# A change to a kernel

A Trainium2 kernel in raw Bass. Each change is traced through the code before it is run; then its result is given, and at the end why.

## The inputs

From the reference program:

~~~python
kernel_name = 'mk_adj_seq_d1_adj_r2_db3cd1'
~~~

The reference program's inputs, by name, type and shape:

~~~text
x: float32 [4096, 256]
adj: int32 [4096, 4096]
L0_gnn_Wq: float32 [256, 256]
L0_gnn_bq: float32 [256]
L0_gnn_Wk: float32 [256, 256]
L0_gnn_bk: float32 [256]
L0_gnn_Wv: float32 [256, 256]
L0_gnn_bv: float32 [256]
L0_gnn_Wo: float32 [256, 256]
L0_gnn_bo: float32 [256]
L0_gnn_W1: float32 [1024, 256]
L0_gnn_b1: float32 [1024]
L0_gnn_W2: float32 [256, 1024]
L0_gnn_b2: float32 [256]
L0_gnn_ln1_g: float32 [256]
L0_gnn_ln1_b: float32 [256]
L0_gnn_ln2_g: float32 [256]
L0_gnn_ln2_b: float32 [256]
~~~

## The kernel

This version passes the check below. Parts that the changes do not touch are left out, as marked.

~~~python
# ... lines 1 to 13 stand in the diff
    GROUP = P // DK
    GROUPS = HEADS // GROUP
    STACK = 4
    K_HALF = (0, 1, 0, 1)
    Q_HALF = (0, 0, 1, 1)
    KB = D // P
    FB = FF // P
    TILES = N // P
    SUB = BANK // P
    BLOCKS = N // BANK
    SCALE = float(DK) ** -0.5
    MASKED = -1.0e9
    LOWEST = -3.0e38
    CHUNKS = N // BANK
    CONV = BANK
    CONVS = N // CONV
    PAIRED = 2
    EARLY = 2 * PAIRED
    WIDE = 2 * BANK
    PARTS = N // WIDE
    PASSES = PAIRED * PARTS
    UNITS = TILES * HEADS // PAIRED
    HALF_UNITS = UNITS // GROUPS
    EPS = 1e-5
    k_halves = nc.dram_tensor("k_halves", (2, D, N), fp32, kind="Internal").ap()
# ... lines 39 to 51 stand in the diff
        def bank(name):
            return stack.enter_context(nc.psum_tensor(name, [P, BANK], fp32))
        def sem(name):
            return stack.enter_context(nc.semaphore(name))
        return sb, bank, sem
    def token_block(a, b):
        return a[ds(b * BANK, BANK), :].rearrange("(s p) d -> p s d", p=P)
    whole = ExitStack()
    with whole:
        sb, bank, sem = allocators(whole)
        ident = sb("ident", [P, P])
        v_sb = sb("v_sb", [P, GROUP, TILES, DK])
# ... lines 64 to 72 stand in the diff
            b1_cols = sb("b1_cols", [P, FB])
        sb, bank, sem = allocators(whole)
        k_stack = [sb(f"k_stack{h}", [P, N], fp32r) for h in range(GROUP)]
        q_stack = [sb(f"q_stack{i}", [P, GROUP, P], fp32r) for i in range(2 * PAIRED)]
        mask = [sb(f"mask{i}", [P, N], bf16) for i in range(2 * PAIRED)]
# ... lines 78 to 88 left out
        masked = sem("masked")
        wts_in = sem("wts_in")
# ... lines 91 to 96 stand in the diff
                sp.dma_start(q_stack[buf][r * DK:(r + 1) * DK, :, :].bitcast(fp32), src).then_inc(q_in[buf], 16)
        def convert_tile(pool, t, after_part=None):
            tg, buf, pair, side = t % TILES, t % EARLY, t // PAIRED, t % PAIRED
# ... lines 100 to 109 left out
            for c in range(CONVS):
                pool.wait_ge(part[c % 2], 16 * (CONVS // 2) * (t - before) + 16 * (c // 2) + 16)
                if t >= EARLY:
                    pool.wait_ge(masked, scores_of(GROUP * (pair - 2) + GROUP - 1, c // 2, side))
# ... lines 114 to 119 left out
            nc.gpsimd.tensor_copy(mask[buf][:, ds(tg * P, P)], mask_diag[:, :]).then_inc(diag_step, 1)
            pool.wait_ge(diag_step, 3 * t + 3)
            pool.sem_inc(mask_ready, 1)
        def scores_of(u, k, s):
# ... lines 124 to 185 stand in the diff
                nc.gpsimd.memset(ident[:, :], 0.0).then_inc(ident_zeroed, 1)
                pool.wait_ge(ident_zeroed, 1)
                nc.gpsimd.affine_select(out=ident[:, :], in_=ident[:, :], compare_op=ALU.not_equal,
                                        fill=1.0, base=0, pattern=[[-1, P]],
                                        channel_multiplier=1).then_inc(ident_ready, 1)
                def load_part(t, c):
                    if CONVS * t + c >= 2:
                        pool.wait_ge(adj_used, CONVS * t + c - 1)
                    pool.dma_start(adj_part[c % 2][:, :],
                                   adj[t * P:(t + 1) * P, c * CONV:(c + 1) * CONV]).then_inc(early_adj_in[c % 2], 16)
                for c in range(2):
                    load_part(0, c)
                for t in range(PAIRED):
                    if t > 0:
                        pool.wait_ge(mask_ready, t)
                    pool.dma_start(adj_diag[:, :], adj[t * P:(t + 1) * P, t * P:(t + 1) * P]).then_inc(early_diag_in, 16)
                    def load_next(c, t=t):
                        if c + 2 < CONVS:
                            load_part(t, c + 2)
# ... lines 205 to 367 stand in the diff
            TURN_BANKS = 3
            BY_DVE = 2
# ... lines 370 to 376 stand in the diff
            row_sum = sb("row_sum", [P, PAIRED])
            inv_sum = sb("inv_sum", [P, PAIRED, GROUP])
# ... lines 379 to 384 stand in the diff
            k_in = [sem(f"k_in{h}") for h in range(GROUP)]
            v_in = [sem(f"v_in{h}") for h in range(GROUP)]
# ... lines 387 to 415 left out
            def _(sp):
                def load_k(h):
                    sp.wait_ge(scored, scores_of(HALF_UNITS - GROUP + h, PARTS - 1, PAIRED - 1))
                    rows = ds((GROUP + h) * DK, DK)
# ... lines 420 to 425 left out
                def load_tile(t):
                    tg, pair = t % TILES, t // PAIRED
# ... lines 428 to 432 left out
                    for c in range(CONVS):
                        sp.wait_ge(adj_used, CONVS * t + c - 1)
                        sp.dma_start(adj_part[c % 2][:, :],
                                     adj[ds(tg * P, P), c * CONV:(c + 1) * CONV]).then_inc(adj_in[c % 2], 16)
                def store_pair(pair):
                    g, row = divmod(pair, TILES // PAIRED)
                    sp.wait_ge(normed, pair + 1)
                    for s in range(PAIRED):
                        sp.dma_start(ctx_dram[ds((PAIRED * row + s) * P, P), g * P:(g + 1) * P],
                                     ctx_rows[:, s, :, :].rearrange("p h d -> p (h d)")).then_inc(ctx_stored, 16)
                TURN = TILES // PAIRED
# ... lines 444 to 449 stand in the diff
                        load_k(0)
                    if pair == TURN + 1:
                        load_v(2)
                        load_v(3)
                    load_tile(PAIRED * pair + 1)
                    if pair == TURN:
                        load_k(1)
                    store_pair(pair - 2)
                    if pair == TURN:
                        load_v(0)
                        load_k(2)
                        load_v(1)
# ... lines 462 to 471 stand in the diff
                for k, a in row_names.items():
                    sp.dma_start(rows_of[k][:, :], a.partition_broadcast(P)).then_inc(rows_in, 16)
                sp.wait_ge(scored, scores_of(UNITS - GROUP + 2, PARTS - 1, PAIRED - 1))
                for par in range(2):
                    sp.dma_start(x_in_sb[par][:, :, :], token_block(x, par)).then_inc(xr_in[par], 16)
                with nc.allow_non_contiguous_dma(reason="eight columns of biases"):
                    sp.dma_start(b1_cols[:, :], b1.rearrange("(f p) -> p f", p=P)).then_inc(rows_in, 16)
                store_pair(PAIRS_IN_ALL - 1)
                sp.wait_ge(ctx_stored, 16 * TILES * GROUPS)
            @block.gpsimd
            def _(pool):
                for t in range(PAIRED, GROUPS * TILES):
                    convert_tile(pool, t)
            @block.tensor
            def _(pe):
                def score(u, k, s):
# ... lines 488 to 493 stand in the diff
                        pe.wait_ge(q_in[pair_buf + s], 16 * STACK * (u // (2 * GROUP) + 1))
                    if u > 0 or k > 0:
                        pe.wait_ge(masked, scores_of(u, k, s) - PAIRED)
                    for c in range(2):
                        last = nc.tensor.matmul(score_ps[s][:, c * BANK:(c + 1) * BANK],
# ... lines 499 to 502 left out
                def turn(v, k, *fills):
                    if not there(v):
                        return
                    for f in fills:
# ... lines 507 to 510 left out
                        if n >= TURN_BANKS:
                            before, nth = divmod(n - TURN_BANKS, FILLS)
# ... lines 513 to 573 left out
            def _(act):
                def copy(v, k, *fills):
                    if not there(v):
# ... lines 577 to 582 stand in the diff
                        nc.scalar.activation(turned_sb[c][:, :, s, :],
                                             turn_ps[fill_number(v, k, f) % TURN_BANKS][:, :].rearrange(
                                                 "p (j n) -> p j n", j=SUB),
                                             ACT.Copy).then_inc(act_copied, 1)
                def exponent(u, half, s):
# ... lines 588 to 593 left out
                    cols = slice(start, start + 2 * WIDE)
                    nc.scalar.activation(exps[s][:, cols], exps[s][:, cols], ACT.Exp,
                                         bias=neg_max[:, b, s:s + 1], scale=1.0,
# ... lines 597 to 608 left out
            def _(dve):
# ... lines 610 to 612 left out
                def mask_scores(u, k, s):
# ... lines 614 to 618 left out
                    nc.vector.tensor_tensor_reduce(
                        out=exps[s][:, part_of(u, k)], in0=score_ps[s][:, :],
                        in1=mask[u // GROUP % 2 * PAIRED + s][:, k * WIDE:(k + 1) * WIDE],
                        scale=1.0, scalar=LOWEST, op0=ALU.add, op1=ALU.max,
# ... lines 623 to 630 left out
                def copy(v, k):
# ... lines 632 to 637 stand in the diff
                    nc.vector.tensor_copy(turned_sb[c][:, :, s, :],
                                          turn_ps[fill_number(v, k, BY_DVE) % TURN_BANKS][:, :].rearrange(
                                              "p (j n) -> p j n", j=SUB)).then_inc(dve_copied, 1)
                def add_sums(v):
# ... lines 642 to 644 left out
                    nc.vector.tensor_tensor(row_sum[:, :], half_sums[:, v % 2, 0, :],
                                            half_sums[:, v % 2, 1, :], ALU.add).then_inc(sum_found, 1)
# ... lines 647 to 668 left out
                for v in range(-2, UNITS + 1):
# ... lines 670 to 684 left out
                    normalize(v - 1)
# ... lines 686 to 694 stand in the diff
            hidden = sb("hidden", [P, FB, BANK])
            pre = [sb(f"pre{i}", [P, SUB, D]) for i in range(2)]
            stats = [sb(f"stats{i}", [P, SUB, 6]) for i in range(2)]
            mean_var = [sb(f"mean_var{i}", [P, SUB, 2]) for i in range(2)]
# ... lines 699 to 701 left out
            std_inv = [sb(f"std_inv{i}", [P, SUB]) for i in range(2)]
            newton = [sb(f"newton{i}", [P, SUB]) for i in range(2)]
            final = [sb(f"final{i}", [P, SUB, D]) for i in range(2)]
            turn_ps = [bank(f"c_turn_ps{i}") for i in range(2)]
# ... lines 706 to 713 stand in the diff
            h1_copied = sem("h1_copied")
# ... lines 715 to 722 left out
            std_ready = sem("std_ready")
# ... lines 724 to 730 stand in the diff
                def load(b, par):
                    sp.wait_ge(wo_read, 2 * b - 2)
                    sp.dma_start(ctx_in_sb[par][:, :, :], token_block(ctx_dram, b)).then_inc(ctx_in[par], 16)
                    sp.dma_start(x_in_sb[par][:, :, :], token_block(x, b)).then_inc(xr_in[par], 16)
# ... lines 735 to 741 stand in the diff
                for par in range(2):
                    store(BLOCKS - 2 + par, par)
                for par in range(2):
                    sp.wait_ge(out_stored[par], 16 * PAIRS)
# ... lines 746 to 749 left out
                return NORM * (2 * b + (1 if last_block else 2))
# ... lines 751 to 769 stand in the diff
                        if not first:
                            pe.wait_ge(wo_read, 2 * b)
                        for s in range(SUB):
# ... lines 773 to 775 left out
                def project(b):
                    pe.wait_ge(ctx_copied, 2 * b + 2)
                    for k in range(2):
                        for s in range(2):
                            for c in range(KB):
                                last = nc.tensor.matmul(wo_ps[k][:, s * D:(s + 1) * D],
                                                        ctx_t[:, c, (2 * k + s) * P:(2 * k + s + 1) * P],
                                                        wo_cols[:, c, :], start=(c == 0), stop=(c == KB - 1))
                        last.then_inc(wo_done, 1)
# ... lines 785 to 800 left out
                def down(b, first):
                    pe.wait_ge(up_read, FB * b + FB)
                    for k in range(2):
                        if not first:
                            pe.wait_ge(down_read, 2 * b)
                        for s in range(2):
                            for m in range(FB):
                                last = nc.tensor.matmul(down_ps[k][:, s * D:(s + 1) * D],
# ... lines 809 to 831 stand in the diff
                    up(b, par, first)
                    if not (first or last):
                        project(b + 1)
                    down(b, first)
                    if not last:
                        turn_h1(b + 1, 1 - par)
# ... lines 838 to 848 stand in the diff
                        if not first:
                            act.wait_ge(wo_done, 2 * b)
                        nc.scalar.activation(ctx_t[:, c, :], wo_ps[c][:, :], ACT.Copy).then_inc(ctx_copied, 1)
                def h1_copy(b, par, early):
                    for c in range(KB):
                        act.wait_ge(h1_turned, 2 * b + c + 1)
                        if not early:
                            act.wait_ge(up_done, FB * (b - 1))
                        nc.scalar.activation(h1_t[par][:, c, :], turn_ps[c][:, :], ACT.Copy).then_inc(h1_copied, 1)
# ... lines 858 to 873 stand in the diff
                def step(b, par, first, last):
                    if not (first or last):
                        ctx_copy(b + 1, False)
                    for m in range(FB):
                        if m == 2 and not first:
                            root(1, ln2_before(b - 1, False))
                        act.wait_ge(up_done, FB * b + m + 1)
                        if not first:
                            act.wait_ge(down_done, 2 * b)
                        nc.scalar.activation(hidden[:, m, :], up_ps[m % 2][:, :], ACT.Relu,
                                             bias=b1_cols[:, m:m + 1]).then_inc(up_read, 1)
# ... lines 885 to 890 left out
            def _(dve):
                def norm(w, b, done, which, matmuls, bias, bank, read, residual, gain, shift, to, end):
                    for k in range(2):
                        dve.wait_ge(matmuls, 2 * b + k + 1)
                        for s in range(2):
                            last = nc.vector.tensor_tensor(pre[w][:, 2 * k + s, :], bank[k][:, s * D:(s + 1) * D],
# ... lines 897 to 911 left out
                    for s in range(SUB):
                        last = nc.vector.scalar_tensor_tensor(
# ... lines 914 to 931 left out
                    for s in range(SUB):
                        last = nc.vector.scalar_tensor_tensor(
# ... lines 934 to 952 left out
                def step(b, par, first, last):
                    if not first:
                        ln2(b - 1, 1 - par, isinstance(b, int) and b < 3, False)
                    if not last:
# ... lines 957 to 963 stand in the diff
    import numpy as _np
    import concourse.bacc as _bacc
    from concourse import mybir as _mybir
    from concourse.bass_utils import run_bass_kernel_spmd as _run
# ... lines 968 to 974 stand in the diff
    build_gnn_layer(nc, *args, out)
    r = _run(nc, [arrays], core_ids=[0])
    return r.results[0]["out_h2"]
~~~

## The check

Each version is built for the chip and then run in the instruction-level simulator with its race detector on. The run must end, and the outputs must be finite and agree with the reference within bounds. A version can fail by a data race, a semaphore race, a deadlock, NaN or inf, wrong values, a read of memory that it has not written, or a refusal by the build. The simulator fills memory that was never written with NaN and refuses most reads of bytes that still belong to an earlier tile. The race detector takes semaphore waits and drains, with what follows from them, as order. Queue order serves between TensorE's matmuls and transposes, except in the row-tile case below; on another engine it does not order a compute instruction's write after an earlier compute instruction's read, whatever the distance. It also counts as data races, when nothing orders them, two engines on one PSUM bank and 32-partition quadrant, reads included; two matmuls from different row tiles of one tiling mode into one bank and quadrant; and two Pool instructions in which different Q7 cores both read or both write the same 16 partitions, the cores being counted from each operand's start partition. A wait on an engine's compute instruction covers its earlier compute instructions. Most reads of SBUF or PSUM bytes last written under another tensor's name are refused, padding included.

## Change 1, to the kernel above

~~~diff
--- before.py
+++ after.py
@@ -1,13 +1,13 @@
 import concourse.bass as bass
 from concourse import mybir
 from contextlib import ExitStack
-def build_gnn_layer(nc, x, adj, Wq, bq, Wk, bk, Wv, bv, Wo, bo, W1, b1, W2, b2,
+def build_gnn_layer(nc, x, x_cols_dram, adj, Wq, bq, Wk, bk, Wv, bv, Wo, bo, W1, b1, W2, b2,
                     ln1_g, ln1_b, ln2_g, ln2_b, out):
     fp32, fp32r, bf16, i32 = (mybir.dt.float32, mybir.dt.float32r, mybir.dt.bfloat16, mybir.dt.int32)
     ALU, ACT, AX = mybir.AluOpType, mybir.ActivationFunctionType, mybir.AxisListType
     ds = bass.ds
     N, D = x.shape
-    FF = W1.shape[0]
+    FF = W1.shape[1]
     P = 128
     BANK = 512
     HEADS, DK = 8, 32
@@ -39,13 +39,6 @@
     q_halves = nc.dram_tensor("q_halves", (2, D, N), fp32, kind="Internal").ap()
     v_late = nc.dram_tensor("v_late", (GROUP, P, TILES, DK), fp32, kind="Internal").ap()
     ctx_dram = nc.dram_tensor("ctx_rows", (N, D), fp32, kind="Internal").ap()
-    def expected(eng):
-        register = eng.alloc_register()
-        eng.reg_mov(register, 0)
-        return register
-    def wait_then_add(eng, semaphore, register, step):
-        eng.wait_ge(semaphore, register)
-        eng.reg_alu(register, register, step, ALU.add)
     def allocators(stack):
         def sb(name, shape, dt=fp32):
             return stack.enter_context(nc.sbuf_tensor(name, shape, dt))
@@ -64,9 +57,9 @@
         row_names = {"bo": bo, "b2": b2, "g1": ln1_g, "s1": ln1_b, "g2": ln2_g, "s2": ln2_b}
         with ExitStack() as shared:
             sb, _, _ = allocators(shared)
-            w1_rows = sb("w1_rows", [P, FB, D])
-            w2_rows = sb("w2_rows", [P, KB, FF])
-            wo_rows = sb("wo_rows", [P, KB, D])
+            wo_cols = sb("wo_cols", [P, KB, D])
+            w1_cols = sb("w1_cols", [P, KB, FF])
+            w2_cols = sb("w2_cols", [P, FB, D])
             rows_of = {k: sb(f"row_{k}", [P, D]) for k in row_names}
             ctx_in_sb = [sb(f"ctx_in_sb{i}", [P, SUB, D]) for i in range(2)]
             x_in_sb = [sb(f"x_in_sb{i}", [P, SUB, D]) for i in range(2)]
@@ -91,6 +84,9 @@
         rows_in = sem("rows_in")
         ctx_in = [sem(f"ctx_in{i}") for i in range(2)]
         xr_in = [sem(f"xr_in{i}") for i in range(2)]
+        halves_stored = [sem(f"halves_stored{i}") for i in range(2)]
+        direct_stored = sem("direct_stored")
+        v_stored = sem("v_stored")
         def load_q(sp, g, tg, buf):
             for r in range(STACK):
                 src = q_halves[Q_HALF[r], g * P:(g + 1) * P, ds(tg * P, P)].rearrange("(h d) n -> d h n", d=DK)
@@ -124,62 +120,39 @@
             return PASSES * u + PAIRED * k + s + 1
         with ExitStack() as stage:
             sb, bank, sem = allocators(stage)
-            w_rows = [sb(f"w_rows{w}", [P, KB, D]) for w in range(3)]
             w_cols = [sb(f"w_cols{w}", [P, KB, D]) for w in range(3)]
             bias_k = sb("bias_k", [P, KB])
             bias_q = sb("bias_q", [P, KB])
             bias_v = sb("bias_v", [P, 2, D])
-            x_rows = [sb(f"x_rows{i}", [P, SUB, D]) for i in range(2)]
-            x_cols = [sb(f"x_cols{i}", [P, KB, BANK]) for i in range(2)]
-            halves = [[sb(f"halves{i}_{o}", [P, 2, BANK], fp32r) for o in range(1, 4)] for i in range(2)]
-            v_staged = sb("v_staged", [P, GROUP, TILES, DK])
+            x_cols = sb("x_cols", [P, KB, N])
             direct = sb("direct", [P, 2, 2 * BANK], fp32r)
-            w_ps = [bank(f"w_ps{i}") for i in range(2)]
-            x_ps = [bank(f"x_ps{i}") for i in range(2)]
-            qk_ps = [bank(f"qk_ps{i}") for i in range(2)]
+            sb("late_pad", [P, 640])
+            V_RING = 4
+            halves = [[sb(f"halves{i}_{o}", [P, 2, BANK], fp32r) for o in range(3)] for i in range(2)]
+            v_staged = sb("v_staged", [P, GROUP, V_RING * SUB, DK])
+            QK_BANKS = 4
+            qk_ps = [bank(f"qk_ps{i}") for i in range(QK_BANKS)]
             v_ps = [bank(f"v_ps{i}") for i in range(2)]
-            w_in = sem("w_in")
+            w_in = [sem(f"w_in{w}") for w in range(3)]
             bias_in = sem("bias_in")
             bias_scaled = sem("bias_scaled")
+            w_scaled = sem("w_scaled")
             ident_zeroed = sem("ident_zeroed")
             ident_ready = sem("ident_ready")
-            w_turned = sem("w_turned")
-            w_copied = sem("w_copied")
-            x_in = [sem(f"x_in{i}") for i in range(2)]
-            x_turned = sem("x_turned")
-            x_copied = sem("x_copied")
+            x_in = [sem(f"x_in{b}") for b in range(BLOCKS)]
             qk_done = sem("qk_done")
             high_ready = sem("high_ready")
             low_ready = sem("low_ready")
-            halves_stored = [sem(f"halves_stored{i}") for i in range(2)]
-            direct_stored = sem("direct_stored")
-            v_stored = sem("v_stored")
-            last_v_stored = sem("last_v_stored")
             v_done = sem("v_done")
             v_ready = sem("v_ready")
             PAIRS = BLOCKS // 2
-            STORES = 3
             DIRECT = STACK * GROUP
-            ORDER = ((1, 2, 3, 0), (0, 1, 2, 3))
-            def half(par, o, which):
-                if o == 0:
-                    return direct[:, which, par * BANK:(par + 1) * BANK]
-                return halves[par][o - 1][:, which, :]
-            def pairwise(eng, pair):
-                pair(0)
-                with eng.Fori(1, PAIRS) as i:
-                    pair(i)
-            def wait_reused(eng, semaphore, value):
-                if not isinstance(value, int) or value > 0:
-                    eng.wait_ge(semaphore, value)
-            def store_v(eng, b):
-                return eng.dma_start(v_late[:, :, b * SUB:(b + 1) * SUB, :].rearrange("h p t d -> p h t d"),
-                                     v_staged[:, :, b * SUB:(b + 1) * SUB, :])
-            def wait_stored(eng, i, par, o):
-                if o == 0 and par == 0:
-                    wait_reused(eng, direct_stored, 16 * DIRECT * i)
-                elif o == 1:
-                    wait_reused(eng, halves_stored[par], 16 * STORES * i)
+            ITEMS = 8
+            def key_item(i, par):
+                return ITEMS * i + par
+            def half_item(i, par, o):
+                return ITEMS * i + 2 + len(HALF_OF) * par + o
+            HALF_OF = ((1, 0), (1, 1), (0, 1))
             block = stage.enter_context(nc.Block())
             @block.gpsimd
             def _(pool):
@@ -205,163 +178,143 @@
                         elif t + 1 < PAIRED:
                             load_part(t + 1, c + 2 - CONVS)
                     convert_tile(pool, t, load_next)
-                for b in range(BLOCKS - 1):
-                    pool.wait_ge(v_ready, 2 * b + 2)
-                    store_v(pool, b).then_inc(v_stored, 16)
-                pool.wait_ge(v_stored, 16 * (BLOCKS - 1))
+                pool.wait_ge(ident_ready, 1)
             @block.sync
             def _(sp):
-                def load_x(b, par):
-                    sp.dma_start(x_rows[par][:, :, :], token_block(x, b)).then_inc(x_in[par], 16)
-                for rows, w in zip(w_rows, (Wk, Wq, Wv)):
-                    sp.dma_start(rows[:, :, :], w.rearrange("(f p) d -> p f d", p=P)).then_inc(w_in, 16)
-                load_x(0, 0)
+                def load_w(w, a):
+                    sp.dma_start(w_cols[w][:, :, :], a.rearrange("(c p) n -> p c n", p=P)).then_inc(w_in[w], 16)
+                def load_x(b):
+                    sp.dma_start(x_cols[:, :, b * BANK:(b + 1) * BANK],
+                                 x_cols_dram[:, b * BANK:(b + 1) * BANK].rearrange("(c p) n -> p c n", p=P)
+                                 ).then_inc(x_in[b], 16)
+                load_w(0, Wk)
+                load_x(0)
                 with nc.allow_non_contiguous_dma(reason="two columns of biases"):
                     sp.dma_start(bias_k[:, :], bk.rearrange("(f p) -> p f", p=P)).then_inc(bias_in, 16)
                     sp.dma_start(bias_q[:, :], bq.rearrange("(f p) -> p f", p=P)).then_inc(bias_in, 16)
+                load_w(1, Wq)
+                load_x(1)
                 for s in range(2):
                     sp.dma_start(bias_v[:, s, :], bv.partition_broadcast(P)).then_inc(bias_in, 16)
-                load_x(1, 1)
-                low_next = expected(sp)
-                def pair(i, last):
-                    plain = isinstance(i, int)
+                load_w(2, Wv)
+                def spread_keys(i):
+                    sp.wait_ge(low_ready, key_item(i, 1) + 1)
+                    for r in range(STACK):
+                        for h in range(GROUP):
+                            sp.dma_start(k_stack[h][r * DK:(r + 1) * DK, ds(2 * i * BANK, 2 * BANK)].bitcast(fp32),
+                                         direct[h * DK:(h + 1) * DK, K_HALF[r], :].bitcast(fp32)
+                                         ).then_inc(direct_stored, 16)
+                def store_halves(i, par, o):
+                    b = 2 * i + par
+                    w, g = HALF_OF[o]
+                    sp.wait_ge(low_ready, half_item(i, par, o) + 1)
+                    sp.dma_start((k_halves, q_halves)[w][:, g * P:(g + 1) * P, ds(b * BANK, BANK)].rearrange(
+                        "r p n -> p r n"), halves[par][o][:, :, :].bitcast(fp32)).then_inc(halves_stored[par], 16)
+                def store_v(b):
+                    sp.wait_ge(v_ready, 2 * b + 2)
+                    sp.dma_start(v_late[:, :, b * SUB:(b + 1) * SUB, :].rearrange("h p t d -> p h t d"),
+                                 v_staged[:, :, ds(b % V_RING * SUB, SUB), :]).then_inc(v_stored, 16)
+                for i in range(PAIRS):
+                    if i < PAIRS - 1:
+                        load_x(2 * i + 2)
+                        load_x(2 * i + 3)
+                    spread_keys(i)
                     for par in range(2):
-                        if not last:
-                            sp.wait_ge(x_turned, 4 * i + 2 * par + 2)
-                            load_x(2 * i + 2 + par, par)
-                        for nth, o in enumerate(ORDER[par]):
-                            if par == 0 and o == 0:
-                                continue
-                            step = 2 if par == 0 and nth == 2 else 1
-                            if plain:
-                                sp.wait_ge(low_ready, 8 * i + 4 * par + nth + 1)
-                            elif o <= 2:
-                                wait_then_add(sp, low_ready, low_next, step)
-                            else:
-                                sp.wait_ge(low_ready, low_next)
-                            if o > 0:
-                                dst, g = (k_halves, q_halves)[o // KB], o % KB
-                                sp.dma_start(
-                                    dst[:, g * P:(g + 1) * P, ds((2 * i + par) * BANK, BANK)].rearrange("r p n -> p r n"),
-                                    halves[par][o - 1][:, :, :].bitcast(fp32)).then_inc(halves_stored[par], 16)
-                            if not plain and o > 2:
-                                sp.reg_alu(low_next, low_next, step, ALU.add)
-                            rows = (nth,) if last else range(STACK) if nth == 0 else ()
-                            for r in rows if par == 1 else ():
-                                for h in range(GROUP):
-                                    sp.dma_start(
-                                        k_stack[h][r * DK:(r + 1) * DK, ds(2 * i * BANK, 2 * BANK)].bitcast(fp32),
-                                        direct[h * DK:(h + 1) * DK, K_HALF[r], :].bitcast(fp32)
-                                    ).then_inc(direct_stored, 16)
-                pair(0, False)
-                sp.wait_ge(halves_stored[0], 16 * STORES)
-                for tile in range(EARLY):
-                    load_q(sp, 0, tile, tile)
-                sp.reg_mov(low_next, 8 + 1)
-                with sp.Fori(1, PAIRS - 1) as i:
-                    pair(i, False)
-                pair(PAIRS - 1, True)
-                sp.wait_ge(v_ready, 2 * BLOCKS)
-                store_v(sp, BLOCKS - 1).then_inc(last_v_stored, 16)
-                sp.wait_ge(last_v_stored, 16)
-                sp.wait_ge(direct_stored, 16 * DIRECT * PAIRS)
-                for par in range(2):
-                    sp.wait_ge(halves_stored[par], PAIRS * STORES * 16)
+                        for o in range(len(HALF_OF)):
+                            store_halves(i, par, o)
+                        store_v(2 * i + par)
+                    if i == 0:
+                        sp.wait_ge(halves_stored[0], 16 * len(HALF_OF))
+                        for tile in range(EARLY):
+                            load_q(sp, 0, tile, tile)
             @block.tensor
             def _(pe):
-                pe.wait_ge(ident_ready, 1)
-                pe.wait_ge(w_in, 48)
-                for w in range(3):
-                    if w == 2:
-                        pe.wait_ge(w_copied, 1)
+                def project(n, w, f, b):
+                    if n >= QK_BANKS:
+                        pe.wait_ge(low_ready, n - QK_BANKS + 1)
                     for c in range(KB):
-                        for f in range(KB):
-                            last = nc.tensor.transpose(w_ps[w % 2][:, c * D + f * P:c * D + (f + 1) * P],
-                                                       w_rows[w][:, f, c * P:(c + 1) * P], ident[:, :])
-                    last.then_inc(w_turned, 1)
-                pe.wait_ge(w_copied, 3)
-                def turn_x(i, par):
-                    pe.wait_ge(x_in[par], 16 * i + 16)
-                    wait_reused(pe, x_copied, 4 * i + 2 * par)
-                    for c in range(KB):
-                        for s in range(SUB):
-                            last = nc.tensor.transpose(x_ps[c][:, s * P:(s + 1) * P],
-                                                       x_rows[par][:, s, c * P:(c + 1) * P], ident[:, :])
-                        last.then_inc(x_turned, 1)
-                def pair(i):
+                        last = nc.tensor.matmul(qk_ps[n % QK_BANKS][:, :], w_cols[w][:, c, f * P:(f + 1) * P],
+                                                x_cols[:, c, b * BANK:(b + 1) * BANK],
+                                                start=(c == 0), stop=(c == KB - 1))
+                    last.then_inc(qk_done, 1)
+                def values(b):
+                    for k in range(2):
+                        if b > 0:
+                            pe.wait_ge(v_ready, 2 * b)
+                        for s in range(2):
+                            for c in range(KB):
+                                start = b * BANK + (2 * k + s) * P
+                                last = nc.tensor.matmul(v_ps[k][:, s * D:(s + 1) * D], x_cols[:, c, start:start + P],
+                                                        w_cols[2][:, c, :], start=(c == 0), stop=(c == KB - 1))
+                        last.then_inc(v_done, 1)
+                pe.wait_ge(w_in[0], 16)
+                for i in range(PAIRS):
                     for par in range(2):
-                        pe.wait_ge(x_copied, 4 * i + 2 * par + 2)
-                        for nth, o in enumerate(ORDER[par]):
-                            w, f = o // KB, o % KB
-                            n = 8 * i + 4 * par + nth
-                            wait_reused(pe, low_ready, n - 1)
-                            for c in range(KB):
-                                last = nc.tensor.matmul(qk_ps[nth % 2][:, :], w_cols[w][:, c, f * P:(f + 1) * P],
-                                                        x_cols[par][:, c, :], start=(c == 0), stop=(c == KB - 1))
-                            last.then_inc(qk_done, 1)
-                        if par == 0:
-                            turn_x(i, 1)
-                        elif not isinstance(i, int) or i < PAIRS - 1:
-                            turn_x(i + 1, 0)
-                        for k in range(2):
-                            wait_reused(pe, v_ready, 4 * i + 2 * par)
-                            for s in range(2):
-                                for c in range(KB):
-                                    last = nc.tensor.matmul(
-                                        v_ps[k][:, s * D:(s + 1) * D],
-                                        x_cols[par][:, c, (2 * k + s) * P:(2 * k + s + 1) * P],
-                                        w_cols[2][:, c, :], start=(c == 0), stop=(c == KB - 1))
-                            last.then_inc(v_done, 1)
-                turn_x(0, 0)
-                pair(0)
-                with pe.Fori(1, PAIRS - 1) as i:
-                    pair(i)
-                pair(PAIRS - 1)
+                        pe.wait_ge(x_in[2 * i + par], 16)
+                        project(key_item(i, par), 0, 0, 2 * i + par)
+                    if i == 0:
+                        pe.wait_ge(w_scaled, 1)
+                    for par in range(2):
+                        for o, (w, f) in enumerate(HALF_OF):
+                            project(half_item(i, par, o), w, f, 2 * i + par)
+                        if i == 0 and par == 0:
+                            pe.wait_ge(w_in[2], 16)
+                        values(2 * i + par)
             @block.scalar
             def _(act):
-                for w in range(3):
-                    act.wait_ge(w_turned, w + 1)
-                    nc.scalar.activation(w_cols[w][:, :, :].rearrange("p c n -> p (c n)"), w_ps[w % 2][:, :],
-                                         ACT.Copy, scale=SCALE if w == 1 else 1.0).then_inc(w_copied, 1)
+                def high(n, to, bias):
+                    act.wait_ge(qk_done, n + 1)
+                    nc.scalar.activation(to, qk_ps[n % QK_BANKS][:, :], ACT.Identity, bias=bias).then_inc(high_ready, 1)
+                act.wait_ge(w_in[1], 16)
+                nc.scalar.activation(w_cols[1][:, :, :].rearrange("p c n -> p (c n)"),
+                                     w_cols[1][:, :, :].rearrange("p c n -> p (c n)"),
+                                     ACT.Copy, scale=SCALE).then_inc(w_scaled, 1)
                 act.wait_ge(bias_in, 64)
                 nc.scalar.activation(bias_q[:, :], bias_q[:, :], ACT.Copy, scale=SCALE).then_inc(bias_scaled, 1)
                 act.wait_ge(bias_scaled, 1)
-                def pair(i):
+                for i in range(PAIRS):
+                    if i > 0:
+                        act.wait_ge(direct_stored, 16 * DIRECT * i)
                     for par in range(2):
-                        wait_reused(act, v_done, 4 * i + 2 * par - 2)
-                        for c in range(KB):
-                            act.wait_ge(x_turned, 4 * i + 2 * par + c + 1)
-                            nc.scalar.activation(x_cols[par][:, c, :], x_ps[c][:, :], ACT.Copy).then_inc(x_copied, 1)
-                        for nth, o in enumerate(ORDER[par]):
-                            wait_stored(act, i, par, o)
-                            bias = (bias_k, bias_q)[o // KB]
-                            act.wait_ge(qk_done, 8 * i + 4 * par + nth + 1)
-                            nc.scalar.activation(half(par, o, 0), qk_ps[nth % 2][:, :], ACT.Identity,
-                                                 bias=bias[:, o % KB:o % KB + 1]).then_inc(high_ready, 1)
-                pairwise(act, pair)
+                        high(key_item(i, par), direct[:, 0, par * BANK:(par + 1) * BANK], bias_k[:, 0:1])
+                    for par in range(2):
+                        if i > 0:
+                            act.wait_ge(halves_stored[par], 16 * len(HALF_OF) * i)
+                        for o, (w, f) in enumerate(HALF_OF):
+                            high(half_item(i, par, o), halves[par][o][:, 0, :], (bias_k, bias_q)[w][:, f:f + 1])
             @block.vector
             def _(dve):
+                def low(n, to, high_part, bias):
+                    dve.wait_ge(high_ready, n + 1)
+                    nc.vector.scalar_tensor_tensor(out=to, in0=qk_ps[n % QK_BANKS][:, :], scalar=bias,
+                                                   in1=high_part.bitcast(fp32), op0=ALU.add,
+                                                   op1=ALU.subtract).then_inc(low_ready, 1)
+                def values(b):
+                    if b >= V_RING:
+                        dve.wait_ge(v_stored, 16 * (b - V_RING + 1))
+                    for k in range(2):
+                        dve.wait_ge(v_done, 2 * b + k + 1)
+                        for g, (to, at) in enumerate(((v_sb, b), (v_staged, b % V_RING))):
+                            last = nc.vector.tensor_tensor(
+                                to[:, :, ds(at * SUB + 2 * k, 2), :].rearrange("p h s d -> p s h d"),
+                                v_ps[k][:, :].rearrange("p (s g h d) -> p s g h d", s=2, g=GROUPS, h=GROUP)[:, :, g],
+                                bias_v[:, :, g * P:(g + 1) * P].rearrange("p s (h d) -> p s h d", h=GROUP), ALU.add)
+                        last.then_inc(v_ready, 1)
                 dve.wait_ge(bias_in, 64)
                 dve.wait_ge(bias_scaled, 1)
-                def pair(i):
+                for i in range(PAIRS):
+                    if i > 0:
+                        dve.wait_ge(direct_stored, 16 * DIRECT * i)
                     for par in range(2):
-                        for nth, o in enumerate(ORDER[par]):
-                            wait_stored(dve, i, par, o)
-                            bias = (bias_k, bias_q)[o // KB]
-                            dve.wait_ge(high_ready, 8 * i + 4 * par + nth + 1)
-                            nc.vector.scalar_tensor_tensor(
-                                out=half(par, o, 1), in0=qk_ps[nth % 2][:, :], scalar=bias[:, o % KB:o % KB + 1],
-                                in1=half(par, o, 0).bitcast(fp32), op0=ALU.add,
-                                op1=ALU.subtract).then_inc(low_ready, 1)
-                        for k in range(2):
-                            dve.wait_ge(v_done, 4 * i + 2 * par + k + 1)
-                            for g, to in enumerate((v_sb, v_staged)):
-                                last = nc.vector.tensor_tensor(
-                                    to[:, :, ds((2 * i + par) * SUB + 2 * k, 2), :].rearrange("p h s d -> p s h d"),
-                                    v_ps[k][:, :].rearrange("p (s g h d) -> p s g h d", s=2, g=GROUPS, h=GROUP)[:, :, g],
-                                    bias_v[:, :, g * P:(g + 1) * P].rearrange("p s (h d) -> p s h d", h=GROUP), ALU.add)
-                            last.then_inc(v_ready, 1)
-                pairwise(dve, pair)
+                        cols = slice(par * BANK, (par + 1) * BANK)
+                        low(key_item(i, par), direct[:, 1, cols], direct[:, 0, cols], bias_k[:, 0:1])
+                    for par in range(2):
+                        if i > 0:
+                            dve.wait_ge(halves_stored[par], 16 * len(HALF_OF) * i)
+                        for o, (w, f) in enumerate(HALF_OF):
+                            low(half_item(i, par, o), halves[par][o][:, 1, :], halves[par][o][:, 0, :],
+                                (bias_k, bias_q)[w][:, f:f + 1])
+                        values(2 * i + par)
         with ExitStack() as stage:
             sb, bank, sem = allocators(stage)
             FILLS = 2 * PAIRED
@@ -370,7 +323,6 @@
             BY_ACT = (0, 1, 3)
             RING = PARTS + 2
             exps = [sb(f"exps{s}", [P, RING * WIDE]) for s in range(PAIRED)]
-            turned_sb = [sb(f"turned_sb{c}", [P, SUB, PAIRED, P]) for c in range(CHUNKS)]
             part_max = sb("part_max", [P, 2, PAIRED, PARTS])
             neg_max = sb("neg_max", [P, 2, PAIRED])
             half_sums = sb("half_sums", [P, 2, 2, PAIRED])
@@ -379,6 +331,7 @@
             fold = sb("fold", [P, DK])
             ctx_cols = sb("ctx_cols", [P, PAIRED * P])
             ctx_rows = sb("ctx_rows_sb", [P, PAIRED, GROUP, DK])
+            turned_sb = [sb(f"turned_sb{c}", [P, SUB, PAIRED, P]) for c in range(CHUNKS)]
             score_ps = [stage.enter_context(nc.psum_tensor(f"score_ps{s}", [P, WIDE], fp32)) for s in range(PAIRED)]
             turn_ps = [bank(f"turn_ps{i}") for i in range(TURN_BANKS)]
             ctx_ps = bank("ctx_ps")
@@ -444,6 +397,9 @@
                 PAIRS_IN_ALL = GROUPS * TURN
                 for s in range(PAIRED):
                     load_tile(PAIRED + s)
+                for par in range(2):
+                    sp.wait_ge(halves_stored[par], 16 * 3 * BLOCKS // 2)
+                sp.wait_ge(v_stored, 16 * BLOCKS)
                 for pair in range(2, PAIRS_IN_ALL):
                     load_tile(PAIRED * pair)
                     if pair == TURN:
@@ -462,10 +418,10 @@
                         load_k(3)
                 store_pair(PAIRS_IN_ALL - 2)
                 sp.wait_ge(scored, scores_of(UNITS - GROUP, PARTS - 1, PAIRED - 1))
-                sp.dma_start(w1_rows[:, :, :], W1.rearrange("(f p) d -> p f d", p=P)).then_inc(wts_in, 16)
-                sp.dma_start(w2_rows[:, :, :], W2.rearrange("(f p) d -> p f d", p=P)).then_inc(wts_in, 16)
+                sp.dma_start(wo_cols[:, :, :], Wo.rearrange("(c p) n -> p c n", p=P)).then_inc(wts_in, 16)
+                sp.dma_start(w1_cols[:, :, :], W1.rearrange("(c p) n -> p c n", p=P)).then_inc(wts_in, 16)
                 sp.wait_ge(scored, scores_of(UNITS - GROUP + 1, PARTS - 1, PAIRED - 1))
-                sp.dma_start(wo_rows[:, :, :], Wo.rearrange("(f p) d -> p f d", p=P)).then_inc(wts_in, 16)
+                sp.dma_start(w2_cols[:, :, :], W2.rearrange("(m p) n -> p m n", p=P)).then_inc(wts_in, 16)
                 sp.wait_ge(ctx_stored, 16 * ((GROUPS - 1) * TILES + 2 * SUB))
                 for par in range(2):
                     sp.dma_start(ctx_in_sb[par][:, :, :], token_block(ctx_dram, par)).then_inc(ctx_in[par], 16)
@@ -488,6 +444,8 @@
                     if not there(u):
                         return
                     h, pair_buf = u % GROUP, u // GROUP % 2 * PAIRED
+                    if u == 0 and k == 0 and s == 0:
+                        pe.wait_ge(direct_stored, 16 * STACK * GROUP * BLOCKS // 2)
                     if k == 0 and s == 0 and HALF_UNITS <= u < HALF_UNITS + GROUP:
                         pe.wait_ge(k_in[h], 16 * STACK)
                     if k == 0 and h == 0:
@@ -577,6 +535,10 @@
                         return
                     for f in fills:
                         act.wait_ge(turned, fill_number(v, k, f) + 1)
+                        if v == 0 and k == 0 and f == 0:
+                            for par in range(2):
+                                act.wait_ge(halves_stored[par], 16 * 3 * BLOCKS // 2)
+                            act.wait_ge(v_stored, 16 * BLOCKS)
                         if k == 0 and f == 0 and v > 0:
                             act.wait_ge(weighed, v)
                         c, s = 2 * k + f // PAIRED, f % PAIRED
@@ -632,6 +594,10 @@
                     if not there(v):
                         return
                     dve.wait_ge(turned, fill_number(v, k, BY_DVE) + 1)
+                    if v == 0 and k == 0:
+                        for par in range(2):
+                            dve.wait_ge(halves_stored[par], 16 * 3 * BLOCKS // 2)
+                        dve.wait_ge(v_stored, 16 * BLOCKS)
                     if k == 0 and v > 0:
                         dve.wait_ge(weighed, v)
                     c, s = 2 * k + BY_DVE // PAIRED, BY_DVE % PAIRED
@@ -686,9 +652,6 @@
                     mask_scores(v + 2, 0, 0)
         with ExitStack() as stage:
             sb, bank, sem = allocators(stage)
-            wo_cols = sb("wo_cols", [P, KB, D])
-            w1_cols = sb("w1_cols", [P, KB, FF])
-            w2_cols = sb("w2_cols", [P, FB, D])
             ctx_t = sb("ctx_t", [P, KB, BANK])
             h1 = [sb(f"h1_{i}", [P, SUB, D]) for i in range(2)]
             h1_t = [sb(f"h1_t{i}", [P, KB, BANK]) for i in range(2)]
@@ -706,8 +669,6 @@
             wo_ps = [bank(f"wo_ps{i}") for i in range(2)]
             up_ps = [bank(f"up_ps{i}") for i in range(2)]
             down_ps = [bank(f"down_ps{i}") for i in range(2)]
-            wt_turned = sem("wt_turned")
-            wt_copied = sem("wt_copied")
             ctx_turned = sem("ctx_turned")
             ctx_copied = sem("ctx_copied_c")
             h1_turned = sem("h1_turned")
@@ -724,7 +685,6 @@
             final_ready = sem("final_ready")
             out_stored = [sem(f"out_stored{i}") for i in range(2)]
             PAIRS = BLOCKS // 2
-            other_banks = up_ps + down_ps
             block = stage.enter_context(nc.Block())
             @block.sync
             def _(sp):
@@ -735,7 +695,7 @@
                 def store(b, par):
                     sp.wait_ge(final_ready, b + 1)
                     sp.dma_start(token_block(out, b), final[par][:, :, :]).then_inc(out_stored[par], 16)
-                with sp.Fori(0, PAIRS - 1) as i:
+                for i in range(PAIRS - 1):
                     for par in range(2):
                         load(2 * i + 2 + par, par)
                         store(2 * i + par, par)
@@ -751,19 +711,13 @@
             def blockwise(eng, step):
                 for b in range(3):
                     step(b, b % 2, b == 0, False)
-                with eng.Fori(0, (BLOCKS - 4) // 2) as i:
+                for i in range((BLOCKS - 4) // 2):
                     for j in range(2):
                         step(2 * i + 3 + j, (3 + j) % 2, False, False)
                 step(BLOCKS - 1, 1, False, True)
             @block.tensor
             def _(pe):
                 pe.wait_ge(wts_in, 48)
-                def turn_pair(rows, f0, bank):
-                    for c in range(KB):
-                        for f in range(2):
-                            last = nc.tensor.transpose(bank[:, (2 * c + f) * P:(2 * c + f + 1) * P],
-                                                       rows[:, f0 + f, c * P:(c + 1) * P], ident[:, :])
-                    last.then_inc(wt_turned, 1)
                 def turn_ctx(b, par, first):
                     pe.wait_ge(ctx_in[par], 8 * (b - par) + 16)
                     for c in range(KB):
@@ -809,23 +763,11 @@
                                                         hidden[:, m, (2 * k + s) * P:(2 * k + s + 1) * P],
                                                         w2_cols[:, m, :], start=(m == 0), stop=(m == FB - 1))
                         last.then_inc(down_done, 1)
-                turn_pair(wo_rows, 0, turn_ps[0])
                 turn_ctx(0, 0, True)
-                pe.wait_ge(wt_copied, 1)
                 project(0)
-                for n, (f0, bank) in enumerate(zip(range(0, FB, 2), other_banks)):
-                    turn_pair(w1_rows, f0, bank)
-                for n, (m0, bank) in enumerate(zip(range(0, FB, 2), other_banks)):
-                    pe.wait_ge(wt_copied, 1 + n + 1)
-                    for m in range(2):
-                        for f in range(KB):
-                            last = nc.tensor.transpose(bank[:, (2 * m + f) * P:(2 * m + f + 1) * P],
-                                                       w2_rows[:, f, (m0 + m) * P:(m0 + m + 1) * P], ident[:, :])
-                    last.then_inc(wt_turned, 1)
                 turn_ctx(1, 1, False)
                 project(1)
                 turn_h1(0, 0)
-                pe.wait_ge(wt_copied, 1 + 2 * len(other_banks))
                 def step(b, par, first, last):
                     if not (first or last):
                         turn_ctx(b + 1, 1 - par, False)
@@ -838,11 +780,6 @@
                 blockwise(pe, step)
             @block.scalar
             def _(act):
-                def copy_pair(n, cols, f0, bank):
-                    act.wait_ge(wt_turned, n)
-                    nc.scalar.activation(cols[:, :, f0 * P:(f0 + 2) * P],
-                                         bank[:, :].rearrange("p (c n) -> p c n", c=KB),
-                                         ACT.Copy).then_inc(wt_copied, 1)
                 def ctx_copy(b, first):
                     for c in range(KB):
                         act.wait_ge(ctx_turned, 2 * b + c + 1)
@@ -858,16 +795,8 @@
                 def root(w, before):
                     act.wait_ge(ln_step, before + 11)
                     nc.scalar.activation(std[w][:, :], var_eps[w][:, :], ACT.Sqrt).then_inc(std_ready, 1)
-                copy_pair(1, wo_cols, 0, turn_ps[0])
                 ctx_copy(0, True)
                 act.wait_ge(rows_in, 16 * (len(row_names) + 1))
-                for n, bank in enumerate(other_banks):
-                    copy_pair(2 + n, w1_cols, 2 * n, bank)
-                for n, bank in enumerate(other_banks):
-                    act.wait_ge(wt_turned, 2 + len(other_banks) + n)
-                    nc.scalar.activation(w2_cols[:, 2 * n:2 * n + 2, :],
-                                         bank[:, :].rearrange("p (m n) -> p m n", m=2),
-                                         ACT.Copy).then_inc(wt_copied, 1)
                 ctx_copy(1, False)
                 root(0, 0)
                 h1_copy(0, 0, True)
@@ -957,7 +886,7 @@
                         ln1(b + 1, 1 - par, False)
                 blockwise(dve, step)
                 ln2(BLOCKS - 1, 1, False, True)
-_INS = ["x", "adj", "L0_gnn_Wq", "L0_gnn_bq", "L0_gnn_Wk", "L0_gnn_bk", "L0_gnn_Wv", "L0_gnn_bv", "L0_gnn_Wo",
+_INS = ["x", "x_T", "adj", "L0_gnn_Wq", "L0_gnn_bq", "L0_gnn_Wk", "L0_gnn_bk", "L0_gnn_Wv", "L0_gnn_bv", "L0_gnn_Wo",
         "L0_gnn_bo", "L0_gnn_W1", "L0_gnn_b1", "L0_gnn_W2", "L0_gnn_b2", "L0_gnn_ln1_g", "L0_gnn_ln1_b",
         "L0_gnn_ln2_g", "L0_gnn_ln2_b"]
 def kernel(**inputs):
@@ -968,7 +897,10 @@
     nc = _bacc.Bacc("TRN2", target_bir_lowering=False, num_devices=1)
     arrays, args = {}, []
     for name in _INS:
-        a = _np.ascontiguousarray(inputs[name])
+        a = inputs[name[:-2]].T if name == "x_T" else inputs[name]
+        if name.startswith("L0_gnn_W"):
+            a = a.T
+        a = _np.ascontiguousarray(a)
         arrays[f"in_{name}"] = a
         args.append(nc.dram_tensor(f"in_{name}", a.shape, _mybir.dt.from_np(a.dtype), kind="ExternalInput").ap())
     out = nc.dram_tensor("out_h2", inputs["x"].shape, _mybir.dt.float32, kind="ExternalOutput").ap()
~~~

### Trace

1. Hunks, in order:
 - Signature gains `x_cols_dram`; `FF = W1.shape[1]`; the register helpers go.
 - Shared tiles become `wo_cols`, `w1_cols`, `w2_cols`, allocated in that order.
 - `halves_stored`, `direct_stored`, `v_stored` move to the outer scope.
 - Stage 1 loads transposed weights and x directly. `x_cols` holds all tokens, `qk_ps` has 4 banks, `late_pad` is added, and `v_staged` becomes a ring of `V_RING = 4`. Pool's `v_stored` waits and sync's final waits go.
 - Stage 2: `turned_sb` moves last. Waits on the three store semaphores appear on sync, PE, ACT and DVE.
 - Stage 3: the weight transposes, `wt_turned` and `wt_copied` go; loops become Python loops.
 - The host transposes x and the weights.

2. Host layout. `name.startswith("L0_gnn_W")` transposes all six matrices, so W1 arrives as (D, FF) and `shape[1]` is FF. "(c p) n -> p c n" puts the contraction index on partitions, as `w_cols[w][:, c, f * P:(f + 1) * P]` needs. `_INS` puts `x_T` second, matching the signature. Shapes agree.

3. Is Wq scaled before use? ACT waits `w_in[1]`, scales in place and increments `w_scaled`. PE waits `w_scaled` after the two key items, which use only `w_cols[0]`. `w_in[2]` is waited before `values(0)`. Each `x_in[b]` has one DMA and one wait of 16. `bias_in` 64 is four DMAs. All are full totals.

4. PSUM ring. PE order per pair is 8i, 8i+1, then 8i+2..4, `values(2i)`, 8i+5..7, `values(2i+1)`. ACT takes the same item order; DVE takes the same order with its values in the same places. Item 4 reuses bank 0 after `low_ready` 1, and DVE's item 0 itself waited `high_ready` 1, so both readers are done. A middle item, 13, waits 10. The last, 31, waits 28. Six banks are used. For values, PE waits `v_ready` 2b before writing block b's banks. There is no cycle among PE, ACT and DVE.

5. Reuse of `halves` and `direct`. ACT at i=1 waits `halves_stored[0]` ≥ 48, then at i=2 ≥ 96. Stores of pair i cannot be issued before ACT and DVE write pair i, so each target is the total of everything issued on that semaphore. `direct_stored` 256·i is also a total. A shared semaphore is sound there.

6. Reuse of `v_staged`. DVE: `if b >= V_RING: dve.wait_ge(v_stored, 16 * (b - V_RING + 1))`. For b=4 it waits 16, for b=5 32, for b=7 64. Sync issues `store_v(b)` after `v_ready` 2b+2, with nothing between that waits on `v_stored`. Before DVE reaches `values(4)` it has finished values 0..3, so `v_ready` is 8 and stores 0, 1, 2 and 3 may all have been issued. Can 16 be met by something other than store 0? Every store adds 16 to the same semaphore, so store 1's increments can count towards it.

7. Does anything order store 0 before store 1? The Trainium skill's DMA page says completion is not FIFO per issuing engine, and that two DMAs in flight sharing one semaphore let an intermediate wait pass before the first has landed; it asks for one semaphore per in-flight slot. Sync's waits between the stores include `low_ready` 8, `v_ready` 4, `halves_stored[0]` 48 and `low_ready` 10. None is on `v_stored`. Later waits on `halves_stored[1]` concern other DMAs; the strongly ordered increment might help per SDMA engine on the chip, but it is no semaphore edge from store 0 to DVE. So `wait 16` at b=4 can be met by different increments, and DVE's write to slot 0 then meets store 0's read. Unlike step 5, the target is not the total issued. This stays open.

8. In contrast, other streams split by slot: `adj_in[c % 2]`, `q_in[buf]`, `ctx_in[par]`, and here even `x_in[b]`. The `v_stored` ring is the exception.

9. Stage 2 over in-flight stores. With N=4096 (assumed), stage 1 offsets are: weights, biases and `bias_v` 8256 with padding, `x_cols` to 41024, `direct` to 49216, `late_pad` to 51776, then `halves` and `v_staged`. Stage 2: `exps` to 49152, small tiles, `fold`, `ctx_cols` and `ctx_rows` to about 51520, then `turned_sb`. So `exps` lies over `direct`; PE waits `direct_stored` 16·16·8//2 = 1024 before the first score, and DVE writes `exps` only from those scores. `turned_sb` lies over `halves` and `v_staged`. ACT's first copy waits both `halves_stored` at 192 and `v_stored` at 128, and DVE's first copy does too; these are totals. Order holds.

10. DRAM reads. `load_q` of tiles 0..3 reads block 0 after `halves_stored[0]` 48, its three stores. Later loads follow sync's waits for 192, 192 and 128, except `load_tile(2)` and `load_tile(3)`, whose q tiles are already loaded; whether `load_tile` skips them stands in omitted lines.

11. Shared weights over `k_stack`. `wo_cols` 0–2048 and `w1_cols` to 10240 lie in `k_stack0` and follow scores of UNITS-GROUP. `w2_cols` 10240–18432 crosses into `k_stack1`; it waits UNITS-GROUP+1. Closed by that wait.

12. Space: stage 1 is about 84544 B and stage 2 was about 84288, so the peak grows about 256 B. The full total needs omitted lines 78–88 and cannot be formed.

13. Stage 3. PE keeps `wts_in` 48, which now covers the direct writers of all weight tiles. `project(0)` waits `ctx_copied` 2, and `turn_ctx(1)` waits `wo_read` 2. `isinstance(b, int) and b < 3` is still false for b ≥ 3. Removed `wt_copied` waits protected only removed copies. Pool waits `ident_ready` before the block ends, which replaces PE's former wait.

14. Weighing: values, layouts and the stage handover hold. The one fault found is the intermediate `v_stored` wait at b=4..7, which different in-flight stores can meet; the data race on `v_staged` would follow from it. Forecast: a semaphore race on `v_stored`. The doubt is whether the detector treats same-queue stores as ordered.

Verdict before the run: it fails with a semaphore race (chance of passing: 36 in 100).

### Result

The version passed the check. It also gave the right result on a Trainium2 chip.

## Why change 1 passed

A near version was refused by the build:

~~~text
AssertionError: ran out of SBUF while allocating tensor v_staged (dt.float32[128, 4, 32, 32]); need 16384B, have 8224B (base=221120, top=229344)
  line 904, in kernel: build_gnn_layer(nc, *args, out)
  line 131, in build_gnn_layer: v_staged = sb("v_staged", [P, GROUP, TILES, DK])
  line 44, in sb: return stack.enter_context(nc.sbuf_tensor(name, shape, dt))
~~~

From that version to this one:

~~~diff
--- before.py
+++ after.py
@@ -128,6 +128,7 @@
             direct = sb("direct", [P, 2, 2 * BANK], fp32r)
             sb("late_pad", [P, 640])
+            V_RING = 4
             halves = [[sb(f"halves{i}_{o}", [P, 2, BANK], fp32r) for o in range(3)] for i in range(2)]
-            v_staged = sb("v_staged", [P, GROUP, TILES, DK])
+            v_staged = sb("v_staged", [P, GROUP, V_RING * SUB, DK])
             QK_BANKS = 4
             qk_ps = [bank(f"qk_ps{i}") for i in range(QK_BANKS)]
@@ -213,5 +214,5 @@
                     sp.wait_ge(v_ready, 2 * b + 2)
                     sp.dma_start(v_late[:, :, b * SUB:(b + 1) * SUB, :].rearrange("h p t d -> p h t d"),
-                                 v_staged[:, :, b * SUB:(b + 1) * SUB, :]).then_inc(v_stored, 16)
+                                 v_staged[:, :, ds(b % V_RING * SUB, SUB), :]).then_inc(v_stored, 16)
                 for i in range(PAIRS):
                     if i < PAIRS - 1:
@@ -290,9 +291,11 @@
                                                    op1=ALU.subtract).then_inc(low_ready, 1)
                 def values(b):
+                    if b >= V_RING:
+                        dve.wait_ge(v_stored, 16 * (b - V_RING + 1))
                     for k in range(2):
                         dve.wait_ge(v_done, 2 * b + k + 1)
-                        for g, to in enumerate((v_sb, v_staged)):
+                        for g, (to, at) in enumerate(((v_sb, b), (v_staged, b % V_RING))):
                             last = nc.vector.tensor_tensor(
-                                to[:, :, ds(b * SUB + 2 * k, 2), :].rearrange("p h s d -> p s h d"),
+                                to[:, :, ds(at * SUB + 2 * k, 2), :].rearrange("p h s d -> p s h d"),
                                 v_ps[k][:, :].rearrange("p (s g h d) -> p s g h d", s=2, g=GROUPS, h=GROUP)[:, :, g],
                                 bias_v[:, :, g * P:(g + 1) * P].rearrange("p s (h d) -> p s h d", h=GROUP), ALU.add)
~~~

The tightest place is stage 1's SBUF. With the full `[P, GROUP, TILES, DK]`, `v_staged` needs 4·32·32·4 = 16384 B. The near version's message gives exactly that need and 8224 B left. Here `V_RING = 4` and `V_RING * SUB` make it 4·16·32·4 = 8192 B, so it fits with 32 B over.

The ring makes reuse the next risk: block 4 overwrites block 0's slot. `dve.wait_ge(v_stored, 16 * (b - V_RING + 1))` waits for a partial total, but DVE has already passed `halves_stored[par]` at `16 * len(HALF_OF) * i`. For block 4 that is 96 on `halves_stored[0]`, the total of all six such stores possible by then. Sync issues the last three after `store_v(0)` and `store_v(1)`. Both kinds of store have 128 partitions outermost, so k = 16. The Trainium skill's DMA page says an increment lands only after every earlier write of that SDMA engine, across its queues. Hence at 96 stores 0 and 1 have landed and `v_stored` is already at least 32. Blocks 5, 6 and 7 have the same cover.

Within one ring the checker orders a later packet's write after an earlier packet's read, so the total of 96, which needs every engine's increments, also covers store 0's reads of the slot. It does not order a write after an earlier write there; how it orders the increments on `v_stored` is not shown.

The trace in hindsight. Step 7 went wrong. It set aside the `halves_stored` waits with "it is no semaphore edge from store 0 to DVE", without running the order. Sync's program order puts `store_v(0)` and `store_v(1)` before pair 1's `store_halves`, and DVE waits 96 on `halves_stored[0]` before `values(4)`. The page's strongly ordered increment carries the earlier stores with that total, so the `v_stored` wait is already met. Of DVE's `halves_stored` waits, step 7 named only those on `halves_stored[1]` and passed over this nearer one; the `halves_stored[0]` 48 it lists is sync's own wait.

The quoted warning about a shared semaphore is true of an intermediate count alone when nothing orders the increments; here a full total on another semaphore stands in front. Step 14 then ranked that partial wait as the fault.

Step 12's 84544 B recounts correctly, and it rightly left the total open; the message now supplies the base. It did not note that `V_RING` exists to save 8192 B. Step 5's totals hold.

To carry over. When a buffer becomes a ring guarded by a partial count on a shared DMA semaphore, check whether the reuser has already waited for the full total of a later DMA from the same issuer on the same SDMA engines, before calling the count ambiguous.
